# A change to a kernel

A Trainium2 kernel in raw Bass. Each change is traced through the code before it is run; then its result is given, and at the end why.

## The kernel

This version passes the check below. Parts that the changes do not touch are left out, as marked.

~~~python
from contextlib import ExitStack
import concourse.bass as bass
from concourse import mybir
F32 = mybir.dt.float32
BF16 = mybir.dt.bfloat16
U32 = mybir.dt.uint32
ALU = mybir.AluOpType
ACT = mybir.ActivationFunctionType
AX = mybir.AxisListType
P = 128
C = 64
WIN = 7
WT = WIN * WIN
WP = 64
NE = 8
WS = 8
ST = WS * WS
CONV = 4
NS = 16
RK = 4
DI = 128
EC = 32
HID = 256
TOPK = 8
BANK = 512
SLOTS = 2
RESET = 1.0e15
BIG = 1.0e30
UNIT = 16
TILES = 2 * UNIT
RA = 4
RH = 8
RC = 8
SMALL = 21
TAKEN = -3.0e38
def banks(n):
    return [(a, min(a + BANK, n)) for a in range(0, n, BANK)]
def program(nc, x, wq, wk, wv, wo, gamma, beta, mean, var, router_w, router_b, expert_w, expert_b,
            pos, w_in, conv_w, conv_b, w_xproj, w_dt, b_dt, a_log, d_skip, w_out,
            gate_w, gate_b, weight1, weight2, out, x2, x3, logits, tokens):
    B, _, H, W = x.shape
    HW = H * W
    NP = B // 2
    TA = WIN * W
    NWA = W // WIN
    SA = H // WIN
    TB = WS * W
    NWB = W // WS
    SB = H // WS
    NCH = TB // P
    def pairs(t):
        return t.rearrange("(k i) c h w -> k (i c) (h w)", i=2)
    x_v, out_v = pairs(x), pairs(out)
    with ExitStack() as top:
        def sbuf(name, shape, dt=F32, on=top):
            return on.enter_context(nc.sbuf_tensor(name, shape, dt))
        def psum(name, shape, dt=F32, on=top):
            return on.enter_context(nc.psum_tensor(name, shape, dt))
        phase_sems = []
        def new_sem(name, turn=0):
            handle = nc.alloc_semaphore(name=name)
            phase_sems.append(handle)
            if turn:
                nc.sync.sem_inc(handle, turn)
            return handle
        def end_phase():
            nc.clear_and_free_semaphores(phase_sems)
            phase_sems.clear()
            nc.all_engine_barrier()
        def new_sems(name, n=SLOTS, turn=0):
            return [new_sem(f"{name}{i}", turn) for i in range(n)]
        ident = sbuf("ident", [P, P])
        ident_bf = sbuf("ident_bf", [P, P], BF16)
        center = sbuf("center", [P, P])
        average = sbuf("average", [P, P])
        pos_t = sbuf("pos_t", [P, ST])
# ... lines 77 to 106 left out
        with ExitStack() as st:
# ... lines 108 to 118 left out
            taps = sbuf("taps", [P, DI, CONV], on=st)
            pq = psum("pq", [P, BANK], on=st)
            pv = psum("pv", [P, BANK], on=st)
            pd = psum("pd", [P, BANK], on=st)
            zeroed = new_sem("setup_zeroed")
            loaded = new_sem("setup_loaded")
# ... lines 125 to 158 left out
            with nc.Block() as block:
                @block.sync
                def _(sp):
                    sp.wait_ge(zeroed, 7)
                    for dst, src in loads:
                        with nc.allow_non_contiguous_dma(reason="small weights, once"):
                            sp.dma_start(dst, src).then_inc(loaded, 16)
                    sp.wait_ge(loaded, 16 * len(loads))
                @block.gpsimd
                def _(pool):
                    g = nc.gpsimd
                    n = [0]
                    def link(ins):
                        n[0] += 1
                        ins.then_inc(masks, 1)
                        pool.wait_ge(masks, n[0])
                    def mark(t, pattern, base=0):
                        link(g.affine_select(out=t, in_=t, compare_op=ALU.not_equal, fill=1.0, base=base,
                                             pattern=pattern, channel_multiplier=1))
# ... lines 178 to 188 left out
                    link(g.iota(rank8[:], pattern=[[-1, NE]], base=NE, channel_multiplier=0,
                                allow_small_or_imprecise_dtypes=True))
                @block.scalar
                def _(act):
                    act.wait_ge(zeroed, 10)
                    act.wait_ge(loaded, 16 * len(loads))
                    nc.scalar.activation(inv_row[:], bn_row[:, 3, :], ACT.Ln, bias=eps_bn[:]).then_inc(acts, 1)
                    act.wait_ge(acts, 1)
                    nc.scalar.activation(inv_row[:], inv_row[:], ACT.Exp, scale=-0.5).then_inc(acts, 1)
                    nc.scalar.activation(decay[:], decay[:], ACT.Exp).then_inc(acts, 1)
                @block.tensor
                def _(pe):
                    pe.wait_ge(loaded, 16 * len(loads))
                    nc.tensor.matmul(pq[:, 0:C], wq2[:].rearrange("m i c -> m (i c)"), wk_t[:],
                                     start=True, stop=True).then_inc(prods, 1)
                    nc.tensor.matmul(pv[:, 0:C], wv2[:].rearrange("m i c -> m (i c)"), wo_t[:],
                                     start=True, stop=True).then_inc(prods, 1)
                    nc.tensor.matmul(pd[:, 0:DI], wx4[:], wdt[:], start=True, stop=True).then_inc(prods, 1)
                @block.vector
                def _(dve):
# ... lines 209 to 219 left out
                    def link(ins):
                        n[0] += 1
                        ins.then_inc(dves, 1)
                        dve.wait_ge(dves, n[0])
                    link(v.tensor_tensor(center[:], ident[:], average[:], ALU.subtract))
                    link(v.tensor_tensor(inv_row[:], inv_row[:], bn_row[:, 0, :], ALU.mult))
                    link(v.tensor_tensor(tmp_row[:], inv_row[:], bn_row[:, 2, :], ALU.mult))
# ... lines 227 to 247 left out
        def phase_a():
            HALF = SA // SLOTS
            with ExitStack() as st:
                def sb(name, shape, dt=F32):
                    return [sbuf(f"{name}{i}", shape, dt, st) for i in range(SLOTS)]
                xt = sb("a_x", [P, TA])
                sq = sb("a_sq", [P, TA])
                xw = sb("a_xw", [P, NWA, WP])
                ts = sb("a_t", [P, NWA, WP])
# ... lines 257 to 260 left out
                sm = sb("a_sm", [P, NWA])
                x1 = sb("a_x1", [P, TA])
                xn = sb("a_xn", [P, TA])
                xd = [sbuf(f"a_xd{i}", [P, TA], F32, st) for i in range(2 * SLOTS)]
                xg = [sbuf(f"a_xg{i}", [P, TA], F32, st) for i in range(4 * SLOTS)]
                res = sb("a_res", [P, TA])
                lg = sb("a_lg", [W, 2 * WIN, NE])
                ex = sb("a_ex", [W, 2 * WIN, NE])
# ... lines 269 to 272 left out
                g3 = sb("a_g3", [W, WIN, 48], BF16)
                gt = sb("a_gt", [48, TA], BF16)
                pa = [psum(f"a_pa{i}", [P, 2 * BANK], F32, st) for i in range(SLOTS)]
                pb = [psum(f"a_pb{i}", [P, 2 * BANK], F32, st) for i in range(SLOTS)]
                def sems(name, turn=1):
                    return new_sems("a_" + name, SLOTS, turn)
# ... lines 279 to 294 left out
                def win(t):
                    return t[:].rearrange("p (r w c) -> p r w c", r=WIN, c=WIN)
                def by_win(t):
                    return t[:, :, 0:WT].rearrange("p w (r c) -> p r w c", r=WIN)
                T = NP * HALF
                def halves(eng, half):
                    half(0, 1, None, None)
                    with eng.Fori(1, T) as it:
                        half(1, it, 0, it)
                        half(0, it + 1, 1, it)
                    half(1, T, 0, T)
                    half(None, None, 1, T)
                with nc.Block() as block:
                    @block.sync
                    def _(sp):
                        def load(s, k, j, it):
                            sp.wait_ge(x1_ready[s], it)
                            sp.dma_start(xt[s][:], x_v[k, :, bass.ds((j * SLOTS + s) * TA, TA)]).then_inc(x_loaded[s], 16)
                        def store(s, it):
                            sp.wait_ge(res_ready[s], it + 1)
                            sp.dma_start(x2[:, bass.ds(((it - 1) * SLOTS + s) * TA, TA)], res[s][:]).then_inc(stored[s], 16)
                        def copies(s, it):
                            sp.wait_ge(xn_ready[s], it + 1)
                            for i in range(2):
                                src = xn[s][C * i:C * i + C, :]
                                for e in range(2):
                                    sp.dma_start(xd[2 * s + i][C * e:C * e + C, :], src).then_inc(copied[s], 16)
# ... lines 322 to 337 left out
                        copies(0, T)
                        store(1, T - 1)
                        copies(1, T)
                        store(0, T)
                        store(1, T)
                        for s in range(SLOTS):
                            sp.wait_ge(stored[s], 16 * (T + 1))
                    @block.gpsimd
                    def _(pool):
                        for s in range(SLOTS):
                            nc.gpsimd.memset(xw[s][:], 0.0).then_inc(pads_zero, 1)
                            nc.gpsimd.memset(pr[s][:], 0.0).then_inc(pads_zero, 1)
                    @block.scalar
                    def _(act):
                        a = nc.scalar.activation
                        def half(s, it, m, im):
                            if m is not None:
                                act.wait_ge(small[m], SMALL * im + 3)
                                a(ex[m][:], lg[m][:], ACT.Exp).then_inc(expl_ready[m], 1)
                            if s is not None:
                                act.wait_ge(xc_ready[s], it + 1)
                                a(sq[s][:], pa[s][:, 0:TA], ACT.Square).then_inc(sq_ready[s], 1)
                                act.wait_ge(var_ready[s], it + 1)
                                a(sq[s][:], pb[s][:, 0:TA], ACT.Ln, bias=eps_6[:]).then_inc(ln_ready[s], 1)
                                act.wait_ge(ln_ready[s], it + 1)
                                a(sq[s][:], sq[s][:], ACT.Exp, scale=-0.5).then_inc(rstd_ready[s], 1)
                                act.wait_ge(t_ready[s], it + 1)
                                a(ts[s][:].rearrange("p w t -> p (w t)"), pb[s][:, 0:NWA * WP], ACT.Copy).then_inc(ts_ready[s], 1)
                            if m is not None:
                                act.wait_ge(gtr_ready[m], im + 1)
                                a(gt[m][:].rearrange("g (r w) -> g r w", r=WIN),
                                  pb[m][0:48, 0:WIN * P].rearrange("g (r w) -> g r w", r=WIN)[:, :, 0:W], ACT.Copy).then_inc(gt_ready[m], 1)
                            if s is not None:
                                act.wait_ge(sub_ready[s], it + 1)
                                a(pr[s][:, :, 0:WT], pr[s][:, :, 0:WT], ACT.Exp).then_inc(exp_ready[s], 1)
                                act.wait_ge(tr_ready[s], it + 1)
                                a(pt[s][:].rearrange("p w t -> p (w t)"), pb[s][:, 0:NWA * WP], ACT.Copy).then_inc(pt_ready[s], 1)
                                act.wait_ge(xc2_ready[s], it + 1)
                                a(sq[s][:], pa[s][:, 0:TA], ACT.Square).then_inc(sq2_ready[s], 1)
                                act.wait_ge(var2_ready[s], it + 1)
                                a(sq[s][:], pb[s][:, 0:TA], ACT.Ln, bias=eps_bn[:]).then_inc(ln2_ready[s], 1)
                                act.wait_ge(ln2_ready[s], it + 1)
                                a(sq[s][:], sq[s][:], ACT.Exp, scale=-0.5).then_inc(rstd2_ready[s], 1)
                        nc.scalar.preload_act_table_set("natural_log_exp_and_others")
                        act.wait_ge(pads_zero, 2 * SLOTS)
                        halves(act, half)
                    @block.vector
                    def _(dve):
                        v = nc.vector
                        shape = [W, 2 * WIN, NE]
                        rank = rank8[0:W, :].unsqueeze(1).broadcast_to(shape)
                        bias = b_router[0:W, :].unsqueeze(1).broadcast_to(shape)
                        def half(s, it, m, im):
                            if s is not None:
                                score = pa[s][:].rearrange("p (w t) -> p w t", t=WP)[:, :, 0:WT]
                                row_max = mx[s][:].unsqueeze(2).broadcast_to([P, NWA, WT])
                            if m is not None:
                                wide = g1[m][:].unsqueeze(2).broadcast_to(shape)
                            def part(n):
                                return g3[m][:, :, 16 * n:16 * n + 16]
                            def rows(t):
                                return t[:].rearrange("p (r i) e -> p r (i e)", i=2)
                            def chain(n):
                                dve.wait_ge(small[m], SMALL * im + n)
                            def experts(lo, hi):
                                for x in range(lo, hi):
                                    if x == 0:
                                        dve.wait_ge(copied[m], 64 * im + 32)
                                    dve.wait_ge(gate_ready[m], NE * im + x + 1)
                                    if x >= 4:
                                        dve.wait_ge(moe_ready[m], NE // 2 * im + x // 2 - 1)
                                    v.tensor_tensor(xg[4 * m + x % 4][:], xd[2 * m + x % 2][:], pb[m][:, 0:TA], ALU.mult).then_inc(xg_ready[m], 1)
                            if m is not None:
                                dve.wait_ge(rout_ready[m], im + 1)
                                v.tensor_tensor(lg[m][:], pa[m][0:W, 0:2 * WIN * NE].rearrange("p (r e) -> p r e", e=NE), bias,
                                                ALU.add).then_inc(small[m], 1)
                                chain(1)
                                v.tensor_reduce(g1[m][:], lg[m][:], AX.X, ALU.max).then_inc(small[m], 1)
                                chain(2)
                                v.tensor_tensor(lg[m][:], lg[m][:], wide, ALU.subtract).then_inc(small[m], 1)
                                chain(3)
                                v.scalar_tensor_tensor(cd[m][:], lg[m][:], 0.0, rank, ALU.is_ge, ALU.mult).then_inc(small[m], 1)
                                chain(4)
                                v.tensor_reduce(g1[m][:], cd[m][:], AX.X, ALU.max).then_inc(small[m], 1)
                                chain(5)
                                v.tensor_tensor(o1[m][:], cd[m][:], wide, ALU.is_equal).then_inc(small[m], 1)
                                dve.wait_ge(expl_ready[m], im + 1)
                                chain(6)
                                v.scalar_tensor_tensor(lg[m][:], o1[m][:], -BIG, lg[m][:], ALU.mult, ALU.add).then_inc(small[m], 1)
                                chain(7)
                                v.tensor_reduce(g1[m][:], lg[m][:], AX.X, ALU.max).then_inc(small[m], 1)
                                chain(8)
                                v.tensor_tensor(cd[m][:], lg[m][:], wide, ALU.is_ge).then_inc(small[m], 1)
                                chain(9)
                                v.tensor_tensor(cd[m][:], cd[m][:], rank, ALU.mult).then_inc(small[m], 1)
                                chain(10)
                                v.tensor_reduce(g1[m][:], cd[m][:], AX.X, ALU.max).then_inc(small[m], 1)
                                chain(11)
                                v.tensor_tensor(o2[m][:], cd[m][:], wide, ALU.is_equal).then_inc(small[m], 1)
                                chain(12)
                                v.tensor_tensor(o1[m][:], o1[m][:], o2[m][:], ALU.add).then_inc(small[m], 1)
                                chain(13)
                                v.tensor_tensor(o1[m][:], o1[m][:], ex[m][:], ALU.mult).then_inc(small[m], 1)
                                chain(14)
                                v.tensor_reduce(g1[m][:], o1[m][:], AX.X, ALU.add).then_inc(small[m], 1)
                                chain(15)
                                v.reciprocal(g1[m][:], g1[m][:]).then_inc(small[m], 1)
                            if s is not None:
                                dve.wait_ge(rstd_ready[s], it + 1)
                                for side in range(2):
                                    ws = slice(side * (NWA // 2), (side + 1) * (NWA // 2))
                                    v.tensor_tensor(by_win(xw[s][:, side::2, :]), win(pa[s][:, 0:TA])[:, :, ws], win(sq[s])[:, :, ws],
                                                    ALU.mult).then_inc(xw_ready[s], 1)
                            if m is not None:
                                chain(16)
                                v.tensor_tensor(o1[m][:], o1[m][:], wide, ALU.mult).then_inc(small[m], 1)
                                chain(17)
                                v.tensor_copy(part(0), rows(o1[m])).then_inc(small[m], 1)
                                chain(18)
                                v.tensor_tensor(rows(cd[m]), rows(o1[m]), part(0), ALU.subtract).then_inc(small[m], 1)
                                chain(19)
                                v.tensor_copy(part(1), rows(cd[m])).then_inc(small[m], 1)
                                chain(20)
                                v.tensor_tensor(part(2), rows(cd[m]), part(1), ALU.subtract).then_inc(small[m], 1)
                                experts(0, 1)
                            if s is not None:
                                dve.wait_ge(score_ready[s], it + 1)
                                v.tensor_reduce(mx[s][:], score, AX.X, ALU.max).then_inc(max_ready[s], 1)
                            if m is not None:
                                experts(1, 2)
                            if s is not None:
                                dve.wait_ge(max_ready[s], it + 1)
                                v.tensor_tensor(pr[s][:, :, 0:WT], score, row_max, ALU.subtract).then_inc(sub_ready[s], 1)
                            if m is not None:
                                experts(2, 3)
                            if s is not None:
                                dve.wait_ge(exp_ready[s], it + 1)
                                v.tensor_reduce(sm[s][:], pr[s][:, :, 0:WT], AX.X, ALU.add).then_inc(sum_ready[s], 1)
                                dve.wait_ge(sum_ready[s], it + 1)
                                v.reciprocal(mx[s][:], sm[s][:]).then_inc(rec_ready[s], 1)
                                dve.wait_ge(rec_ready[s], it + 1)
                                v.tensor_tensor(pr[s][:, :, 0:WT], pr[s][:, :, 0:WT], row_max, ALU.mult).then_inc(prob_ready[s], 1)
                            if m is not None:
                                experts(3, 4)
                            if s is not None:
                                dve.wait_ge(v_ready[s], it + 1)
                                v.tensor_tensor(vw[s][:], pa[s][:, 0:NWA * WP].rearrange("p (w t) -> p w t", t=P),
                                                shift[:].unsqueeze(1).broadcast_to([P, NWA // 2, P]), ALU.add).then_inc(vw_ready[s], 1)
                            if m is not None:
                                experts(4, 6)
                            if s is not None:
                                dve.wait_ge(o_ready[s], it + 1)
                                v.tensor_tensor(win(x1[s]), by_win(pb[s][:].rearrange("p (w t) -> p w t", t=WP)), win(xt[s]),
                                                ALU.add).then_inc(x1_ready[s], 1)
                            if m is not None:
                                experts(6, 8)
                            if s is not None:
                                dve.wait_ge(rstd2_ready[s], it + 1)
                                v.tensor_tensor(xn[s][:], pa[s][:, 0:TA], sq[s][:], ALU.mult).then_inc(xn_ready[s], 1)
                            if m is not None:
                                dve.wait_ge(acc_ready[m], im + 1)
                                dve.wait_ge(stored[m], 16 * im)
                                v.tensor_tensor(res[m][:], pa[m][:, 0:TA], x1[m][:], ALU.add).then_inc(res_ready[m], 1)
                        dve.wait_ge(pads_zero, 2 * SLOTS)
                        halves(dve, half)
                    @block.tensor
                    def _(pe):
                        mm = nc.tensor.matmul
                        def strip(dst, weight, src):
                            for a, b in banks(TA):
                                last = mm(dst[:, a:b], weight, src[:, a:b], start=True, stop=True)
                            return last
                        def half(s, it, m, im):
                            def spread_gate(x):
                                for a, b in banks(TA):
                                    last = mm(pb[m][:, a:b], pick[:, NE // 2 * (x % 2) + x // 2, :], gt[m][:, a:b], start=True, stop=True)
                                last.then_inc(gate_ready[m], 1)
                            def experts(lo, hi):
                                for x in range(lo, hi):
                                    pe.wait_ge(xg_ready[m], NE * im + x + 1)
                                    if x < NE - 1:
                                        spread_gate(x + 1)
                                    if x % 2 == 0:
                                        continue
                                    for a, b in banks(TA):
                                        for i in range(2):
                                            last = mm(pa[m][C * i:C * i + C, a:b], w_exp[:, x // 2, :], xg[4 * m + (x - 1) % 4 + i][:, a:b],
                                                      start=(x == 1), stop=False)
                                    last.then_inc(moe_ready[m], 1)
                            if s is not None:
                                pe.wait_ge(x_loaded[s], 16 * it + 16)
                                pe.wait_ge(res_ready[s], it)
                                strip(pa[s], center[:], xt[s]).then_inc(xc_ready[s], 1)
                                pe.wait_ge(sq_ready[s], it + 1)
                                strip(pb[s], average[:], sq[s]).then_inc(var_ready[s], 1)
                                pe.wait_ge(xw_ready[s], 2 * it + 2)
                                for a, b in banks(NWA * WP):
                                    last = mm(pb[s][:, a:b], w_qk[:], xw[s][:].rearrange("p w t -> p (w t)")[:, a:b],
                                              start=True, stop=True)
                                last.then_inc(t_ready[s], 1)
                            if m is not None:
                                pe.wait_ge(small[m], SMALL * im + SMALL)
                                for r in range(WIN):
                                    last = mm(pb[m][0:48, r * P:r * P + W], g3[m][:, r, :], ident_bf[0:W, 0:W],
                                              start=True, stop=True)
                                last.then_inc(gtr_ready[m], 1)
                                pe.wait_ge(gt_ready[m], im + 1)
                                spread_gate(0)
                            if s is not None:
                                pe.wait_ge(pads_zero, 2 * SLOTS)
                                pe.wait_ge(ts_ready[s], it + 1)
                                for w in range(NWA):
                                    for i in range(2):
                                        r = slice(C * i, C * i + C)
                                        last = mm(pa[s][r, w * WP:w * WP + WT], ts[s][r, w, :], xw[s][r, w, 0:WT],
                                                  start=True, stop=True)
                                last.then_inc(score_ready[s], 1)
                            if m is not None:
                                experts(0, 2)
                            if s is not None:
                                pe.wait_ge(sub_ready[s], it + 1)
                                for w in range(NWA // 2):
                                    last = mm(pa[s][:, w * P:(w + 1) * P], xw[s][:, 2 * w:2 * w + 2, :].rearrange("p w t -> p (w t)"),
                                              w_vo[:], start=True, stop=True)
                                last.then_inc(v_ready[s], 1)
                            if m is not None:
                                experts(2, 3)
                            if s is not None:
                                pe.wait_ge(prob_ready[s], it + 1)
                                for w in range(NWA // 2):
                                    last = nc.tensor.transpose(pb[s][:, w * P:(w + 1) * P],
                                                               pr[s][:, 2 * w:2 * w + 2, :].rearrange("p w t -> p (w t)"), ident[:])
                                last.then_inc(tr_ready[s], 1)
                            if m is not None:
                                experts(3, 5)
                            if s is not None:
                                pe.wait_ge(pads_zero, 2 * SLOTS)
                                pe.wait_ge(pt_ready[s], it + 1)
                                pe.wait_ge(vw_ready[s], it + 1)
                                for w in range(NWA):
                                    side, q = w // (NWA // 2), w % (NWA // 2)
                                    h = slice(WP * side, WP * side + WP)
                                    for i in range(2):
                                        last = mm(pb[s][C * i:C * i + C, w * WP:w * WP + WT], vw[s][h, q, C * i:C * i + C],
                                                  pt[s][h, q, WP * i:WP * i + WT], start=True, stop=True)
                                last.then_inc(o_ready[s], 1)
                            if m is not None:
                                experts(5, 6)
                            if s is not None:
                                pe.wait_ge(x1_ready[s], it + 1)
                                strip(pa[s], center[:], x1[s]).then_inc(xc2_ready[s], 1)
                            if m is not None:
                                experts(6, 7)
                            if s is not None:
                                pe.wait_ge(sq2_ready[s], it + 1)
                                strip(pb[s], average[:], sq[s]).then_inc(var2_ready[s], 1)
                            if m is not None:
                                experts(7, 8)
                                for n in range(3):
                                    for a, b in banks(TA):
                                        last = mm(pa[m][:, a:b], b_exp3[:, n, :], gt[m][:, a:b], start=False, stop=(n == 2))
                                last.then_inc(acc_ready[m], 1)
                            if s is not None:
                                pe.wait_ge(xn_ready[s], it + 1)
                                for r in range(WIN):
                                    last = mm(pa[s][0:W, r * 2 * NE:(r + 1) * 2 * NE], xn[s][:, r * W:(r + 1) * W], w_router[:],
                                              start=True, stop=True)
                                last.then_inc(rout_ready[s], 1)
                        pe.wait_ge(pads_zero, 2 * SLOTS)
                        halves(pe, half)
        def phase_b():
            N = NP * SB
            HH = UNIT
            START = ("xc", "var", "conv", "z", "pre", "xp")
            EVEN = ("xc", "var", "conv", "pre", "xp", "z", "out")
            ODD = ("xc2", "var2", "conv", "pre", "xp", "z", "lgp", "tok")
            FINAL = ("out", "xc2", "var2", "lgp", "tok")
            NEXT = ("conv", "pre", "xp", "z")
            FIRST_TURN = [(0, n) for n in EVEN if n != "out"] + [(1, n) for n in NEXT]
            TURN = [(0, n) for n in EVEN] + [(1, n) for n in ODD]
            LAST_TURN = [(0, n) for n in NEXT + ("out",)] + [(1, n) for n in ("xc2", "var2", "lgp", "tok")]
            MIDDLE, FIRST, ALMOST, LAST = "middle", "first", "almost", "last"
            HALF = TB // 2
            SL = NWB * (CONV - 1 + ST)
            assert N >= 4
            def spot(i, name, it, kind):
                if kind == FIRST:
                    return len(START) + FIRST_TURN.index((i, name))
                if kind == LAST:
                    return len(START) + len(FIRST_TURN) + len(TURN) * (N - 2) + LAST_TURN.index((i, name))
                return len(TURN) * it + (len(START) + len(FIRST_TURN) - 2 * len(TURN) + TURN.index((i, name)))
            def spot_final(name):
                return len(START) + len(FIRST_TURN) + len(TURN) * (N - 2) + len(LAST_TURN) + FINAL.index(name)
            rows_d = nc.dram_tensor("d_rows", [2, 2 * NS, TB], F32, kind="Internal").ap()
            dt_d = nc.dram_tensor("d_dt", [2, P, TB], F32, kind="Internal").ap()
            dtu_d = nc.dram_tensor("d_dtu", [2, P, TB], F32, kind="Internal").ap()
            with ExitStack() as st:
                def sb(name, shape, dt=F32):
                    return sbuf("b_" + name, shape, dt, st)
                def ring(name, n):
                    return [sb(f"{name}{i}", [P, TB]) for i in range(n)]
                def sem(name, turn=1):
                    return new_sem("b_" + name, turn)
                def sems(name, n=2, turn=1):
                    return [sem(f"{name}{i}", turn) for i in range(n)]
                xt = sb("x", [P, TB])
                xr = sb("xr", [P, TB])
                sq = sb("sq", [P, TB])
                xc = sb("xc", [P, TB])
                seq = [sb(f"seq{i}", [P, NWB, CONV - 1 + ST]) for i in range(2)]
                x3s = sb("x3s", [P, TB])
                sq2 = sb("sq2", [P, TB])
                xl = sb("xl", [P, TB])
                lg = sb("lg", [2 * EC, TB])
                tok = sb("tok", [P, TB])
                gate = ring("gate", 2)
                yz = ring("yz", 2)
                u = ring("u", 2)
                dtb = sb("dt", [P, TB])
                soft = sb("soft", [P, TB])
                rows = [sb(f"rows{i}", [4 * NS, TB]) for i in range(2)]
                dts = ring("dts", 4)
                dus = ring("dus", 4)
                bt = ring("bt", 2)
                ct = ring("ct", 2)
                hh = ring("h", HH)
                aa = psum("b_a", [P, 2 * BANK], F32, st)
                bb = psum("b_b", [P, 2 * BANK], F32, st)
                ww = psum("b_w", [P, 2 * BANK], F32, st)
                yy = psum("b_y", [P, 2 * BANK], F32, st)
                pads_zero, aa_zero = sem("pads", 0), sem("aa0", 0)
                x_loaded, xr_loaded, shifted = (sem(n, v) for n, v in (("loaded", 0), ("xrl", 0), ("shifted", 0)))
                x3_stored, lg_stored, tok_stored = sem("x3st", 16), sem("lgst", 16), sem("tokst", 32)
                rows_stored, dt_stored, dtu_stored = ([sem(f"{n}{i}", 16 * i) for i in range(2)] for n in ("rowst", "dtst", "dtust"))
                dts_in, dus_in = (sems(n, 4, 16) for n in ("dtsin", "dusin"))
                bt_in, ct_in = (sems(n, 2, 48) for n in ("btin", "ctin"))
                made, moved = sem("made"), sem("moved")
                sq_ready, rstd_ready, xn_ready, seq_ready = (sem(n) for n in ("sq", "rstd", "xn", "seq"))
                abs_ready, e_ready, l_ready, dt_ready, dtu_ready = (sem(n) for n in ("abs", "e", "l", "dt", "dtu"))
                skip_ready, yz_ready, gate_ready = (sem(n) for n in ("skip", "yz", "gate"))
                a_done, h_done = (sem(n, 2 * TILES) for n in ("a", "h"))
                b_done, hc_done = sem("b", TILES - 8), sem("hc", TILES)
                pb_done, bt_spread, folded = (sem(n, 8) for n in ("pb", "spread", "fold"))
                sq2_ready, rstd2_ready, xl_ready = (sem(n) for n in ("sq2", "rstd2", "xl"))
                nc.all_engine_barrier()
                def win(t):
                    return t[:, 0:TB].rearrange("p (r w c) -> p r w c", r=WS, c=WS)
                def seqs(t):
                    return t[:, 0:TB].rearrange("p (w r c) -> p r w c", r=WS, c=WS)
                def half(t, k):
                    return t[:, HALF * k:HALF * k + HALF]
                def bank(t, k):
                    return t[:, BANK * k:BANK * k + HALF]
                def steps(t):
                    return t.rearrange("p (w t) -> p w t", t=ST)[:, :, 1:ST]
                tokens_v = tokens.rearrange("(i r p) c -> i p r c", i=2, p=P)
                def unit_no(i, it):
                    return it * 2 + i
                def tile_no(i, t, it):
                    return it * TILES + (UNIT * i + t + 1)
                def row_no(i, row, it):
                    return it * 8 + (4 * i + row + 1)
                def half_no(i, t, k, it):
                    return it * (2 * TILES) + (2 * UNIT * i + 2 * t + k + 1)
                def b_no(i, t, it):
                    return it * (TILES - 8) + ((UNIT - 4) * i + t - t // 4)
                def turns(unit):
                    def run(eng):
                        for i in range(2):
                            unit(i, 1, FIRST)
                        with eng.Fori(2, N - 1) as it:
                            for i in range(2):
                                unit(i, it, MIDDLE)
                        for it, kind in ((N - 1, ALMOST), (N, LAST)):
                            for i in range(2):
                                unit(i, it, kind)
                    return run
                with nc.Block() as block:
                    @block.sync
                    def _(sp):
                        def load_dts(b, par):
                            src = dt_d[par, 32 * b:32 * b + 32, :].unsqueeze(1).broadcast_to([32, 4, TB])
                            sp.dma_start(dts[b][:], src).then_inc(dts_in[b], 16)
                        def load_dus(b, par):
                            src = dtu_d[par, 32 * b:32 * b + 32, :].unsqueeze(1).broadcast_to([32, 4, TB])
                            sp.dma_start(dus[b][:], src).then_inc(dus_in[b], 16)
                        def load_bt(m, par):
                            src = rows_d[par, 4 * m:4 * m + 4, :].unsqueeze(0).broadcast_to([32, 4, TB])
                            sp.dma_start(bt[m % 2][:], src).then_inc(bt_in[m % 2], 16)
                        def load_ct(m, par):
                            src = rows_d[par, NS + 4 * m:NS + 4 * m + 4, :].unsqueeze(0).broadcast_to([32, 4, TB])
                            sp.dma_start(ct[m % 2][:], src).then_inc(ct_in[m % 2], 16)
                        def shift_seq(o):
                            sp.wait_ge(seq_ready, 2 * o + 1)
                            for i in range(2):
                                flat = seq[i][:].rearrange("p w t -> p (w t)")
                                sp.dma_start(flat[C * (1 - i):C * (1 - i) + C, 0:SL - 2],
                                             flat[C * i:C * i + C, 2:SL]).then_inc(shifted, 16)
                        def store_rows(par):
                            sp.dma_start(rows_d[par, :, :], rows[par][0:2 * NS, :]).then_inc(rows_stored[par], 16)
                        def store_dt(par, o):
                            sp.wait_ge(dt_ready, o)
                            sp.dma_start(dt_d[par, :, :], dtb[:]).then_inc(dt_stored[par], 16)
                        def store_dtu(par, o):
                            sp.wait_ge(dtu_ready, o)
                            sp.dma_start(dtu_d[par, :, :], soft[:]).then_inc(dtu_stored[par], 16)
                        def store_tokens(p):
                            for i in range(2):
                                sp.dma_start(tokens_v[i, :, bass.ds(p * NCH, NCH), :],
                                             tok[:].rearrange("p (n i c) -> p n i c", i=2, c=C)[:, :, i, :]).then_inc(tok_stored, 16)
                        def unit(i, it, kind):
# ... lines 749 to 753 left out
                            if i == 1 and kind in (FIRST, MIDDLE):
                                sp.dma_start(xt[:], x2[:, bass.ds((it + 1) * TB, TB)]).then_inc(x_loaded, 16)
                            if i == 0 and kind != FIRST:
                                sp.dma_start(xr[:], x2[:, bass.ds((it - 2) * TB, TB)]).then_inc(xr_loaded, 16)
# ... lines 758 to 795 left out
                            if i == 1 and kind != FIRST:
# ... lines 797 to 799 left out
                                store_tokens(it - 2)
                        sp.dma_start(xt[:], x2[:, 0:TB]).then_inc(x_loaded, 16)
                        sp.wait_ge(made, START.index("xc") + 2)
                        sp.dma_start(xt[:], x2[:, TB:2 * TB]).then_inc(x_loaded, 16)
                        shift_seq(1)
                        store_dt(0, 2)
# ... lines 806 to 830 left out
                        def products(j, o):
                            pool.wait_ge(l_ready, o)
                            nc.gpsimd.tensor_tensor(dtb[:], dtb[:], soft[:], ALU.add).then_inc(dt_ready, 1)
                            pool.wait_ge(dt_ready, o)
                            nc.gpsimd.tensor_tensor(soft[:], dtb[:], u[j][:], ALU.mult).then_inc(dtu_ready, 1)
                        def norm(c, o):
                            pool.wait_ge(rstd_ready, o + 1)
                            pool.wait_ge(moved, c + 2)
                            nc.gpsimd.tensor_tensor(xc[:], xc[:], sq[:], ALU.mult).then_inc(xn_ready, 1)
                        def final_norm(c, q):
                            pool.wait_ge(rstd2_ready, q + 1)
                            pool.wait_ge(moved, c + 2)
                            nc.gpsimd.tensor_tensor(xl[:], xl[:], sq2[:], ALU.mult).then_inc(xl_ready, 1)
# ... lines 844 to 856 left out
                        def inputs(i, m, it):
                            if m == 0:
                                pool.wait_ge(dus_in[0], 16 * unit_no(i, it))
                            pool.wait_ge(bt_in[m % 2], it * 64 + (32 * i + 16 * (m // 2)))
                            pool.wait_ge(folded, row_no(i, m, it) - 4)
                            nc.gpsimd.tensor_tensor(hh[4 * m][:], dus[0][:], bt[m % 2][:], ALU.mult).then_inc(pb_done, 1)
# ... lines 863 to 894 left out
                        def move(c, dst, func=ACT.Copy, rows=P, **more):
                            act.wait_ge(made, c + 2)
                            a(dst, ww[0:rows, 0:TB], func, **more).then_inc(moved, 1)
                        def softplus_start(c):
                            act.wait_ge(made, c + 2)
                            a(soft[:], ww[:, 0:TB], ACT.Abs, bias=dt_bias[:]).then_inc(abs_ready, 1)
                            a(dtb[:], ww[:, 0:TB], ACT.Relu, bias=dt_bias[:]).then_inc(moved, 1)
                        def softplus_end(o):
                            act.wait_ge(abs_ready, o)
                            a(soft[:], soft[:], ACT.Exp, scale=-1.0).then_inc(e_ready, 1)
                            act.wait_ge(e_ready, o)
                            a(soft[:], soft[:], ACT.Ln, bias=one_col[:]).then_inc(l_ready, 1)
                        def norm_start(c, o):
                            act.wait_ge(seq_ready, 2 * o - 1)
                            act.wait_ge(made, c + 2)
                            a(sq[:], ww[:, 0:TB], ACT.Square).then_inc(sq_ready, 1)
                            a(xc[:], ww[:, 0:TB], ACT.Copy).then_inc(moved, 1)
                        def norm_end(c):
                            act.wait_ge(made, c + 2)
                            a(sq[:], ww[:, 0:TB], ACT.Ln, bias=eps_6[:]).then_inc(moved, 1)
                            act.wait_ge(moved, c + 2)
                            a(sq[:], sq[:], ACT.Exp, scale=-0.5).then_inc(rstd_ready, 1)
                        def final_start(c, o):
                            act.wait_ge(xl_ready, o)
                            act.wait_ge(made, c + 2)
                            a(sq2[:], ww[:, 0:TB], ACT.Square).then_inc(sq2_ready, 1)
                            a(xl[:], ww[:, 0:TB], ACT.Copy).then_inc(moved, 1)
                        def final_end(c):
                            act.wait_ge(made, c + 2)
                            a(sq2[:], ww[:, 0:TB], ACT.Ln, bias=eps_bn[:]).then_inc(moved, 1)
                            act.wait_ge(moved, c + 2)
                            a(sq2[:], sq2[:], ACT.Exp, scale=-0.5).then_inc(rstd2_ready, 1)
# ... lines 927 to 997 left out
                        def inputs(t, i, it):
                            if t < 4:
                                dve.wait_ge(dus_in[t], 16 * unit_no(i, it))
                            if t % 4 == 1:
                                dve.wait_ge(bt_spread, row_no(i, t // 4, it))
                                dve.wait_ge(folded, row_no(i, t // 4, it) - 4)
                            v.tensor_tensor(hh[t][:], dus[t % 4][:], bb[:, 0:TB], ALU.mult).then_inc(b_done, 1)
                        def scan(t, i, it):
                            if t % 4:
                                dve.wait_ge(b_done, b_no(i, t, it))
                            else:
                                dve.wait_ge(pb_done, row_no(i, t // 4, it))
                            for k in range(2):
                                dve.wait_ge(a_done, half_no(i, t, k, it))
                                v.tensor_tensor_scan(half(hh[t], k), bank(aa, k), half(hh[t], k), 0.0,
                                                     ALU.mult, ALU.add).then_inc(h_done, 1)
                        def scan_before(t, i, it):
                            if t:
                                scan(t - 1, i, it)
                            elif i:
                                scan(UNIT - 1, 0, it)
                            else:
                                scan(UNIT - 1, 1, it - 1)
                        def gated(j, row, o):
                            dve.wait_ge(folded, row)
                            dve.wait_ge(gate_ready, o)
                            v.tensor_tensor(yz[j][:], yy[:, 0:TB], gate[j][:], ALU.mult).then_inc(yz_ready, 1)
                        def residual(c, q):
                            dve.wait_ge(made, c + 2)
                            dve.wait_ge(x3_stored, 16 * q)
                            dve.wait_ge(xr_loaded, 16 * q)
                            v.tensor_tensor(win(x3s), seqs(ww), win(xr), ALU.add).then_inc(moved, 1)
# ... lines 1030 to 1045 left out
                    def _(pe):
                        mm = nc.tensor.matmul
                        def strip(c, weight, src, rows=slice(0, P)):
                            pe.wait_ge(moved, c + 1)
                            for lo, hi in banks(TB):
                                last = mm(ww[rows, lo:hi], weight, src[:, lo:hi], start=True, stop=True)
                            last.then_inc(made, 1)
                        def windows(c, src, weights, shifts):
                            pe.wait_ge(moved, c + 1)
                            for lo, hi in banks(TB):
                                for n, (weight, shift) in enumerate(zip(weights, shifts)):
                                    last = mm(ww[:, lo:hi], weight, src[:, lo // ST:hi // ST, shift:shift + ST],
                                              start=(n == 0), stop=(n == len(weights) - 1))
                            last.then_inc(made, 1)
                        def conv(c, i, o):
                            pe.wait_ge(shifted, 32 * o)
                            windows(c, seq[i], [w_conv[:, i, k, :] for k in range(CONV // 2)], range(CONV // 2))
                        def gate_in(c, i):
                            windows(c, seq[i], [w_z[:, i, :]], [CONV - 1])
                        def norm_start(c, o):
                            pe.wait_ge(x_loaded, 16 * o)
                            strip(c, center[:], xt)
                        def norm_end(c, o):
                            pe.wait_ge(sq_ready, o + 1)
                            strip(c, average[:], sq)
                        def skip_start(i, o):
                            pe.wait_ge(yz_ready, o - 1)
                            for lo, hi in banks(TB):
                                last = mm(yy[:, lo:hi], skip[:], u[i][:, lo:hi], start=True, stop=False)
                            last.then_inc(skip_ready, 1)
                        def spread_row(row, i, it):
                            pe.wait_ge(b_done, b_no(i, 4 * row - 1, it) if row else b_no(i, UNIT - 1, it) - (UNIT - 4))
                            for k, (lo, hi) in enumerate(banks(TB)):
                                q = slice(2 * NS * k, 2 * NS * k + NS)
                                last = mm(bb[:, lo:hi], spread_b[q, row, :], rows[i][q, lo:hi], start=True, stop=True)
                            last.then_inc(bt_spread, 1)
                        def fold_row(row, done):
                            pe.wait_ge(hc_done, done)
                            for lo, hi in banks(TB):
                                for b in range(4):
                                    last = mm(yy[32 * b:32 * b + 32, lo:hi], fold[:], hh[4 * row + b][:, lo:hi],
                                              start=False, stop=(row == 3))
                            last.then_inc(folded, 1)
                        def out_proj(c, o):
                            pe.wait_ge(yz_ready, o)
                            pe.wait_ge(moved, c + 1)
                            for lo, hi in banks(TB):
                                for i in range(2):
                                    last = mm(ww[C * i:C * i + C, lo:hi], w_out_t[:], yz[i][:, lo:hi], start=True, stop=True)
                            last.then_inc(made, 1)
                        def final_start(c):
                            strip(c, center[:], x3s)
                        def final_end(c, q):
                            pe.wait_ge(sq2_ready, q + 1)
                            strip(c, average[:], sq2)
                        def final_products(c, q):
                            pe.wait_ge(xl_ready, q + 1)
                            strip(c, w_gate[:], xl, rows=slice(0, 2 * EC))
                        def transposes(c):
                            pe.wait_ge(moved, c + 1)
                            for n in range(NCH):
                                last = nc.tensor.transpose(ww[:, n * P:(n + 1) * P], xl[:, n * P:(n + 1) * P], ident[:])
                            last.then_inc(made, 1)
# ... lines 1109 to 1161 left out
        def phase_c():
            IMG = min(4, B)
            R = IMG * EC
            CK = TB if HW // TB % 2 == 0 else TB // 2
            NK = HW // CK
            with ExitStack() as st:
                def sb(name, shape, dt=F32):
                    return sbuf("c_" + name, shape, dt, st)
                def sem(name, turn=0):
                    return new_sem("c_" + name, turn)
# ... lines 1172 to 1192 left out
                ys = [sb(f"y{i}", [P, CK]) for i in range(2)]
                pt = psum("c_pt", [P, BANK], F32, st)
                ph = psum("c_ph", [P, BANK], F32, st)
                po = psum("c_po", [P, BANK], F32, st)
                pr = psum("c_pr", [P, BANK], F32, st)
                py = [psum(f"c_py{i}", [P, 2 * BANK], F32, st) for i in range(2)]
                w_loaded, l_loaded, zeroed, top_ready, neg_ready, exp_ready, e8_ready = (
                    sem(n) for n in ("wl", "ll", "zero", "top", "neg", "exp", "e8"))
# ... lines 1201 to 1206 left out
                DV = 6 + TOPK
                for tile in range(B // IMG):
# ... lines 1209 to 1214 left out
                    with nc.Block() as block:
# ... lines 1216 to 1243 left out
                        def _(pool):
                            pool.wait_ge(idx_ready, tile + 1)
                            for n in range(TOPK):
                                nc.gpsimd.indirect_dma_start(out=rows[:, n, :], out_offset=None, in_=tokens,
                                                             in_offset=bass.IndirectOffsetOnAxis(ap=idx[:, n:n + 1], axis=0)).then_inc(gathered, 16)
                        @block.scalar
                        def _(act):
                            a = nc.scalar.activation
                            act.wait_ge(neg_ready, tile + 1)
                            a(gt[:], lt[:], ACT.Exp, bias=neg[:], accum_out=tot[:]).then_inc(exp_ready, 1)
                            a(p8[:], top[:], ACT.Exp, bias=neg[:]).then_inc(e8_ready, 1)
                            act.wait_ge(h_ready, tile + 1)
                            a(hid[:].rearrange("p e b -> p (e b)"), ph[:, 0:2 * EC * IMG], ACT.Gelu).then_inc(gelu_ready, 1)
# ... lines 1257 to 1271 left out
                            def link(ins):
                                n[0] += 1
                                ins.then_inc(chain, 1)
                                dve.wait_ge(chain, n[0])
# ... lines 1276 to 1307 left out
                        def _(pe):
                            mm = nc.tensor.matmul
                            pe.wait_ge(chain, DV * (tile + 1))
                            nc.tensor.transpose(pt[0:C, 0:R], pool_t[:], ident[0:R, 0:R]).then_inc(tr_ready, 1)
# ... lines 1312 to 1314 left out
                            for x in range(EC):
                                for h in range(2):
                                    at = (2 * x + h) * IMG
                                    last = mm(ph[:, at:at + IMG], w1[:, x, h * P:(h + 1) * P], by_expert[:, x, :], start=True, stop=True)
                            last.then_inc(h_ready, 1)
                            pe.wait_ge(gelu_ready, tile + 1)
                            for x in range(EC):
                                dst = po[0:C, x * IMG:(x + 1) * IMG]
                                for h in range(2):
                                    mm(dst, w2[:, x, h, :], hid[:, 2 * x + h, :], start=(h == 0), stop=False)
                                last = mm(dst, w2b[:, x, :], ones[:], start=False, stop=True)
                            last.then_inc(o_ready, 1)
                            pe.wait_ge(ot_ready, tile + 1)
# ... lines 1328 to 1330 left out
                            for kk, turn in turns:
                                with pe.Fori(0, turn) as j:
                                    done = j + (tile * per + kk * half + 1)
                                    for s in range(2):
                                        pe.wait_ge(y_ready[s], done)
                                        for a, b in banks(CK):
                                            last = mm(py[s][:, a:b], mix[:, kk, :], gt[:, bass.ds((j * 2 + s) * CK + a, b - a)],
                                                      start=True, stop=True)
                                        last.then_inc(y_prod[s], 1)
        end_phase()
# ... lines 1341 to 1346 left out
_INS = ['x', 'L0_conv_wq', 'L0_conv_wk', 'L0_conv_wv', 'L0_conv_wo', 'L0_conv_bn_gamma', 'L0_conv_bn_beta',
# ... lines 1348 to 1351 left out
def kernel(**inputs):
# ... lines 1353 to 1357 left out
    args = [nc.dram_tensor(f"in_{name}", arrays[f"in_{name}"].shape, F32, kind="ExternalInput").ap() for name in _INS]
    b, c, h, w = arrays["in_x"].shape
    out = nc.dram_tensor("out", [b, c, h, w], F32, kind="ExternalOutput").ap()
    x2 = nc.dram_tensor("x2", [2 * c, b // 2 * h * w], F32, kind="Internal").ap()
    x3 = nc.dram_tensor("x3", [2 * c, b // 2 * h * w], F32, kind="Internal").ap()
    logits = nc.dram_tensor("logits", [2 * EC, b // 2 * h * w], F32, kind="Internal").ap()
    tokens = nc.dram_tensor("tokens", [b * h * w, C], F32, kind="Internal").ap()
# ... lines 1365 to 1368 left out
~~~

## The check

Each version is built for the chip and then run in the instruction-level simulator with its race detector on. The run must end, and the outputs must be finite and agree with the reference within bounds. A version can fail by a data race, a semaphore race, a deadlock, NaN or inf, wrong values, a read of memory that it has not written, or a refusal by the build. The simulator fills memory that was never written with NaN and refuses most reads of bytes that still belong to an earlier tile.

## Change 1, to the kernel above

~~~diff
--- before.py
+++ after.py
@@ -530,6 +530,8 @@
                                 strip(pa[s], center[:], xt[s]).then_inc(xc_ready[s], 1)
                                 pe.wait_ge(sq_ready[s], it + 1)
                                 strip(pb[s], average[:], sq[s]).then_inc(var_ready[s], 1)
+                                for n in range(6):
+                                    mm(pb[s][:, TA:2 * BANK], center[:], xt[s][:, 0:2 * BANK - TA], start=True, stop=True)
                                 pe.wait_ge(xw_ready[s], 2 * it + 2)
                                 for a, b in banks(NWA * WP):
                                     last = mm(pb[s][:, a:b], w_qk[:], xw[s][:].rearrange("p w t -> p (w t)")[:, a:b],
~~~

### Trace

1. The diff has one hunk, in the TensorE `half` of phase_a, inside `if s is not None`. It adds six matmuls after the variance strip. Each writes `pb[s][:, TA:2 * BANK]` and reads `center[:]` and `xt[s][:, 0:2 * BANK - TA]`, with `start=True, stop=True`. No semaphore is added, waited on or incremented.

2. Shapes. The kernel name carries `nchw128`; the input shapes are not printed. `NWA = W // WIN` and `win` splits each row of `TA = WIN * W` into windows of `WIN` columns, so W is a multiple of 7, and `NWB = W // WS` needs a multiple of 8. The line `score = pa[s][:].rearrange("p (w t) -> p w t", t=WP)` gives 1024/64 = 16 windows, and `row_max` is broadcast to `[P, NWA, WT]`, so NWA = 16 and W // 7 = 16. With `win` needing TA = 7 · NWA · 7, W = 112. Then TA = 784, NWA · WP = 1024, TB = 896 = 7 · 128, all within two banks. The name's 128 is not needed.

3. Is the operand legal? The output is columns 784:1024, 240 fp32 columns, bytes 3136 to 4096 of the tile, wholly in its second bank (columns 512:1024). One matmul stays in one bank. The moving operand is `xt[s][:, 0:240]`, fp32 in SBUF, against the fp32 128×128 `center`. The shapes agree, so the build has no ground here to refuse.

4. Are the read bytes written? `pe.wait_ge(x_loaded[s], 16 * it + 16)` comes earlier in the same `half`, and the load fills all of `xt[s]`. The next load waits on `sp.wait_ge(x1_ready[s], it)`; `x1_ready` follows `o_ready`, which a later matmul raises. The Trainium skill, "TensorE: Matmul & The Clock Gate", states that matmuls complete in program order, so the added reads end before `xt[s]` is reloaded.

5. The neighbours on TensorE. Before: `strip(pb[s], average[:], sq[s]).then_inc(var_ready[s], 1)`, which writes `banks(784)` = (0,512), (512,784). After: `pe.wait_ge(xw_ready[s], 2 * it + 2)`, and only then the `w_qk` matmuls into `pb[s][:, 0:1024]`. In the passing code, that wait keeps TensorE out of `pb[s]` while ScalarE reads the variance. The new matmuls stand before that wait.

6. Who touches `pb[s]` in that window? ScalarE runs `act.wait_ge(var_ready[s], it + 1)` and then `a(sq[s][:], pb[s][:, 0:TA], ACT.Ln, bias=eps_6[:])`. It reads columns 0:784, so both banks, on all 128 partitions. First trip, `half(0, 1, None, None)`: the semaphores start at turn 1, the strip raises `var_ready[0]` to 2, and ScalarE's wait for 2 passes. TensorE goes straight on to the six matmuls into the second bank of `pb[0]`. Nothing makes them wait on `ln_ready[0]`, and nothing makes the Ln wait on them, since they carry no increment and `var_ready` fired before them. The two are unordered, and both are released by the same event.

7. Do disjoint columns save it? The Ln reads 512:784 of the bank and the matmuls write 784:1024, so no byte is shared. The Trainium skill, "PSUM — Partial Sum Buffer", states that two engines on the same bank and quadrant collide even at disjoint columns, a TensorE write with a ScalarE read included, and that guarding must go by bank and quadrant, not by address. Both accesses span all four quadrants of that bank. This is a PSUM bank conflict. It recurs on every trip: for a middle `it = 5`, `var_ready[s]` reaches 6, and for the last, `half(1, T, 0, T)`, it reaches T + 1, with the same pair each time.

8. The values. `start=True` clears the written-bits of the bank, not its data, so the variance in 512:784 keeps its contents. The `w_qk` matmuls later overwrite 0:1024 with `start=True`, so the 240 stray columns never reach a result, and no accumulation group is open in `pb[s]` at this point. Earlier readers of `pb[s]`, such as the `experts` multiplies, finish before `res_ready[s]`, which TensorE has already waited for. No semaphore count moves, so no deadlock or semaphore race arises.

9. Weighing. The build should accept the instructions, the reads are initialized, and the arithmetic is untouched; the matmuls look like filler to keep the array warm in a kernel still meant to be right. The one fault is the unordered TensorE write and ScalarE Ln read in the second bank of `pb[s]`, present from the first trip on every schedule. A pass would need a detector that compares bytes only. The forecast is a data race reported as a PSUM bank conflict.

Verdict before the run: it fails with a data race (chance of passing: 14 in 100).

### Result

The version failed with a data race.

~~~text
PsumBankConflict: PSUM bank conflict (core 0): Activation READ(a_pb0) and the earlier PE WRITE(a_pb0) both use PSUM bank 5, partitions 0-31, and nothing orders them: the earlier instruction is PE instruction #13 and engine Activation is only synchronized with PE instructions through #7.
Prior Instruction I-1211 :  PE Matmult out=[dt.float32@a_pb0_set+784:[[1024, 128], [1, 240]]] in=[dt.float32@a_x0_set:[[784, 128], [1, 240]], dt.float32@center_set:[[128, 128], [1, 128]]] start_tensor_calc=True stop_tensor_calc=True tile_size=(128, 128) tile_position=(0, 0) 
Current Instruction I-666 : ACT Activation wait:S[a_var0]>=2 out=[dt.float32@a_sq0_set:[[784, 128], [1, 784]]] in=[dt.float32@a_pb0_set:[[1024, 128], [1, 784]], dt.float32@eps_6_set:[[1, 128], [1, 1]], 1, 0] func=ActivationFunctionType.Ln  update:S[a_ln0]++1
~~~

## Trying a fix

Step 6 found it, step 7 the disjoint columns: I-1211 is the added matmul (+784, 240 columns), I-666 the Ln released by a_var0>=2, in bank 5. TensorE must wait for the Ln's own a_ln0 increment; before the loop, this keeps the matmuls ahead of the xw_ready wait.

~~~diff
--- before.py
+++ after.py
@@ -531,4 +531,5 @@
                                 pe.wait_ge(sq_ready[s], it + 1)
                                 strip(pb[s], average[:], sq[s]).then_inc(var_ready[s], 1)
+                                pe.wait_ge(ln_ready[s], it + 1)
                                 for n in range(6):
                                     mm(pb[s][:, TA:2 * BANK], center[:], xt[s][:, 0:2 * BANK - TA], start=True, stop=True)
~~~

ScalarE already waits for `ln_ready[s]` at `it + 1` after its Ln, so the count is reachable and means the read of `pb[s]` is over. The next Ln needs a later `var_ready[s]`, raised after this wait, so no increment races. The old `xw_ready` wait already depended on the Ln, so no new deadlock appears. The next reader waits for `t_ready[s]`. The remaining risk is a left-out line; it weighs little. Chance of passing: 95 in 100.

The patched version passed the check.

The run confirms that the single added wait removes the conflict, and the check found no second fault; the patched version was not run on a chip. The line that creates `ln_ready[s]` is left out, so its starting value of 1 is read from ScalarE's own wait for `it + 1` in the version that passes. The patch cures the fault and keeps all six matmuls. It gives up their overlap with the Ln, leaving them the Exp and the `xw` multiplies to run beside. Placing them after the `xw_ready` wait would also order them, but outside the gap that this wait leaves.

## Why change 1 failed

The deciding rule is from the Trainium skill, "PSUM — Partial Sum Buffer": two engines may not use one bank and quadrant unordered, whichever columns they touch. Before the change, `pe.wait_ge(xw_ready[s], 2 * it + 2)` protected the Ln's read, since `xw_ready[s]` follows `rstd_ready[s]`, which follows the Ln.

A chip would be harmed where the two overlap: the page reports a `PSUM_COLLISION` error and mostly wrong data for the reader, disjoint columns included (not run for this kernel).

The trace in hindsight. Steps 6 and 7 decided it: the unordered pair, then the bank rule for disjoint columns. Step 6's closing words, that both are "released by the same event", are wrong: the increment of `var_ready[s]` releases only the Ln, while the six matmuls follow the strip in TensorE's own order and wait for no semaphore after `sq_ready[s]`.

Step 7's count, "for a middle `it = 5`, `var_ready[s]` reaches 6", holds with `it` read as the argument of `half`: the semaphore starts at 1 and the wait is `it + 1`, so `half(1, 5, 0, 5)` brings `var_ready[1]` to 6. Slot 0 is called with the loop variable plus one, so in that same trip of the loop `var_ready[0]` reaches 7.

Step 2 inferred W = 112, and step 6 took the starting value 1 for a semaphore whose creation is left out; the message confirms TA = 784, 240 columns and `a_var0>=2`. Step 9's doubt about a bytes-only detector is settled: the detector reports by bank.

To carry over. When matmuls are added into unused columns of a PSUM tile, find the bank those columns lie in and check that a semaphore orders the new writes against every ScalarE or VectorE access to that bank and quadrant. A position between an increment that releases a reader and the next TensorE wait is the place to test first.
